# A change to a kernel

A Trainium2 kernel in raw Bass. Each change is traced through the code before it is run; then its result is given, and at the end why.

## The inputs

The reference program's inputs, by name, type and shape:

~~~text
r_x_dense: float32 [512, 13]
r_x_sparse: int32 [512, 26]
L0_rec_emb_tables: float32 [26, 12500, 32]
L0_rec_lin_tables: float32 [26, 12500]
L0_rec_W0: float32 [845, 1024]
L0_rec_b0: float32 [1024]
L0_rec_W1: float32 [1024, 512]
L0_rec_b1: float32 [512]
L0_rec_W2: float32 [512, 256]
L0_rec_b2: float32 [256]
L0_rec_Wout: float32 [256, 1]
L0_rec_bout: float32 [1]
~~~

## The kernel

This version passes the check below.

~~~python
from contextlib import ExitStack
import concourse.bass as bass
from concourse import mybir
ALU = mybir.AluOpType
ACT = mybir.ActivationFunctionType
AX = mybir.AxisListType
F32 = mybir.dt.float32
I32 = mybir.dt.int32
U8 = mybir.dt.uint8
P = 128
BLOCK = 32
BANK = 512
QUADS = 6
SLICES = QUADS + 1
TAIL_SLICE = QUADS
BLOCKS = 16
RING = 4
QUARTERS = P // BLOCK
BY_ROW = ((4, 5), (4, 9), (4, 13), (4, 15))
POOL_SHARE = {(4, 5): 64}
LOADED = 32
BATCHES = len(BY_ROW) * P // LOADED
SP_ROWS = [(64, 32)] + [(unit * P + a, n) for unit in range(1, 4) for a, n in ((0, 32), (32, 32), (64, 16))]
ACT_ROWS = {0: [(96, 16)], 1: [(112, 16)]}
ACT_ROWS |= {2 + n: [(P + n // 3 * P + 80 + n % 3 * 16, 16)] for n in range(9)}
def by_gather(q, b):
    return (q, b) not in BY_ROW or (q, b) in POOL_SHARE
def slice_order(b):
    early = [q for q in range(QUADS) if (q, b) in BY_ROW]
    return [TAIL_SLICE] + early + [q for q in range(QUADS) if q not in early]
def slices_before(b):
    return 1 + sum((q, b) in BY_ROW for q in range(QUADS))
def gather_order():
    order = [(TAIL_SLICE, 0)]
    for b in range(BLOCKS):
        if b % 2 == 1 and b != BLOCKS - 1:
            order.append((TAIL_SLICE, b // 2 + 1))
        order += [(q, b) for q in range(QUADS) if by_gather(q, b)]
    return order
def deepfm(nc, table, slots, single_slots, w0, w1, w2, dense_t, columns, spreads, out):
    rows, ROW = table.shape
    D = ROW - 1
    BATCH = out.shape[0]
    EXTRA = dense_t.shape[0]
    IN, H1 = w0.shape
    H2, H3 = w2.shape
    PAIR = P // 2
    TAIL = PAIR + EXTRA
    FEATURES = (IN - EXTRA) // D
    VOCAB = rows // FEATURES
    PAIRS = BLOCKS // 2
    GATHERS = slots.shape[2]
    ROW_BYTES = 4 * ROW
    FIRST = 2 * QUADS + 2
    M1, M2, M3 = H1 // P, H2 // P, H3 // P
    assert BATCH == BLOCKS * BLOCK and D == BLOCK and QUADS * P + TAIL == IN and H3 == 2 * P
    BOUT, SEL = 0, 1
    COLUMNS = columns.shape[1]
    with ExitStack() as ctx:
        def sb(name, shape, dt=F32):
            return ctx.enter_context(nc.sbuf_tensor(name, shape, dt))
        def ps(name, shape):
            return ctx.enter_context(nc.psum_tensor(name, shape, F32))
        def sem(name):
            return ctx.enter_context(nc.semaphore(name))
        slot = sb("slot", [P, 2, GATHERS], I32)
        wrap = sb("wrap", [P, GATHERS])
        wrapped = sb("wrapped", [P, GATHERS])
        low = sb("low", [P, GATHERS])
        row_id = sb("row_id", [P, GATHERS], I32)
        single_slot = sb("single_slot", [BATCHES, 3, LOADED], I32)
        single_wrap = sb("single_wrap", [BATCHES, LOADED])
        single_wrapped = sb("single_wrapped", [BATCHES, LOADED])
        single_low = sb("single_low", [BATCHES, LOADED])
        first_byte = sb("first_byte", [BATCHES, LOADED], I32)
        quad_rows = sb("quad_rows", [P, QUADS, BLOCKS, ROW])
        pair_rows = sb("pair_rows", [P, PAIRS, ROW])
        x_t = sb("x_t", [P, SLICES, BATCH])
        w0_sb = sb("w0_sb", [P, SLICES, H1])
        w1_sb = sb("w1_sb", [P, M1, H2])
        w2_sb = sb("w2_sb", [P, M2, H3])
        col = sb("col", [P, COLUMNS])
        weight = sb("weight", [P, 1])
        warm = sb("warm", [1, 1])
        quad_squares = sb("quad_squares", [P, BLOCKS, QUADS, D])
        pair_squares = sb("pair_squares", [P, PAIRS, D])
        quad_sq = sb("quad_sq", [P, BLOCKS])
        pair_sq = sb("pair_sq", [P, PAIRS])
        quad_lin = sb("quad_lin", [P, BLOCKS])
        part = sb("part", [P, BLOCKS])
        pair_part = sb("pair_part", [P, PAIRS])
        emb_sum = sb("emb_sum", [P, BATCH])
        spread = sb("spread", [P, (H3 + H2 + H3) // QUARTERS])
        zero_row = sb("zero_row", [1, P])
        r1 = sb("r1", [P, BLOCKS, H1 // QUARTERS])
        r2 = sb("r2", [P, BLOCKS, H2 // QUARTERS])
        h1_t = sb("h1_t", [P, BLOCKS, M1, BLOCK])
        h2_t = sb("h2_t", [P, BLOCKS, M2, BLOCK])
        r3 = sb("r3", [P, BLOCKS, H3 // QUARTERS])
        dnn = sb("dnn", [P, BLOCKS])
        s_sq = sb("s_sq", [P, BATCH])
        probs = sb("probs", [1, BATCH])
        ps1 = ps("ps1", [P, M1 // 2, 2, BANK // 2])
        ps2 = ps("ps2", [P, M2 // 2, 2, BANK // 2])
        ps3 = ps("ps3", [P, M3, BANK // 2])
        ps_row = ps("ps_row", [P, BANK])
        slot_loaded = [sem(f"slot_loaded{n}") for n in range(2)]
        single_slot_loaded = sem("single_slot_loaded")
        single_step = sem("single_step")
        first_bytes_ready = sem("first_bytes_ready")
        row_landed = [sem(f"row_landed{n}") for n in range(len(BY_ROW))]
        col_loaded = sem("col_loaded")
        dense_loaded = sem("dense_loaded")
        w0_loaded = [sem(f"w0_loaded{k}") for k in range(SLICES)]
        w1_loaded = [sem(f"w1_loaded{k}") for k in range(2)]
        w2_loaded = sem("w2_loaded")
        warm_set = sem("warm_set")
        id_step = sem("id_step")
        ids_ready = sem("ids_ready")
        stored = sem("stored")
        weight_set = sem("weight_set")
        zeroed = sem("zeroed")
        zero_row_set = sem("zero_row_set")
        spread_loaded = sem("spread_loaded")
        opened = sem("opened")
        l1_biased = sem("l1_biased")
        l2_biased = sem("l2_biased")
        pair_gathered = [sem(f"pair_gathered{n}") for n in range(BLOCKS // 2)]
        gathered = [[sem(f"gathered{b}_{q}") for q in range(QUADS)] for b in range(RING)]
        x_ready = [sem(f"x_ready{b}") for b in range(BLOCKS)]
        l0_done = sem("l0_done")
        r1_ready = sem("r1_ready")
        h1_t_ready = sem("h1_t_ready")
        l1_done = sem("l1_done")
        r2_ready = sem("r2_ready")
        h2_t_ready = sem("h2_t_ready")
        l2_done = sem("l2_done")
        dnn_ready = sem("dnn_ready")
        emb_step = sem("emb_step")
        emb_ready = sem("emb_ready")
        squares_ready = sem("squares_ready")
        lin_ready = sem("lin_ready")
        pair_part_ready = sem("pair_part_ready")
        part_ready = sem("part_ready")
        part_full = sem("part_full")
        s_done = sem("s_done")
        s_sq_ready = sem("s_sq_ready")
        logit_done = sem("logit_done")
        probs_ready = sem("probs_ready")
        l0_out = [[ps1[:, 2 * n + half, 0, 0:P] for half in range(2)] for n in range(2)]
        l1_out = ps2[:, 0, 0, 0:H2 // QUARTERS]
        l2_out = ps2[:, 1, 0, 0:H3 // QUARTERS]
        out_weight = spread[:, 0:H3 // QUARTERS]
        l1_bias = spread[:, H3 // QUARTERS:(H3 + H2) // QUARTERS]
        l2_bias = spread[:, (H3 + H2) // QUARTERS:]
        s_out = ps3[0:BLOCK, 0, 0:D]
        row_out = ps_row[0:1, 0:BLOCK]
        cols = [slice(b * BLOCK, (b + 1) * BLOCK) for b in range(BLOCKS)]
        block = ctx.enter_context(nc.Block())
        table_bytes = table.rearrange("a b -> (a b)").bitcast(U8)
        def fetch_rows(queue, engine, first, count):
            batch, at = divmod(first, LOADED)
            queue.wait_ge(first_bytes_ready, 1)
            _, bytes_ = nc.values_load_multi_w_load_instructions(
                first_byte[batch:batch + 1, at:at + count], engines=[engine], min_val=0,
                max_val=(rows - 1) * ROW_BYTES,
                skip_runtime_bounds_check_because="VectorE has clamped these rows into the table")
            for single, byte in enumerate(bytes_, first):
                unit, p = divmod(single, P)
                q, b = BY_ROW[unit]
                queue.dma_start(quad_rows[p:p + 1, q, b, :].bitcast(U8),
                                table_bytes[bass.ds(byte, ROW_BYTES)].rearrange("(a b) -> a b", a=1)
                                ).then_inc(row_landed[unit], 16)
        @block.sync
        def _(sp):
            sp.dma_start(slot[:, :, 0:FIRST], slots[:, :, 0:FIRST]).then_inc(slot_loaded[0], 16)
            sp.dma_start(single_slot[:], single_slots).then_inc(single_slot_loaded, 16)
            sp.dma_start(slot[:, :, FIRST:GATHERS], slots[:, :, FIRST:GATHERS]).then_inc(slot_loaded[1], 16)
            for first, count in SP_ROWS:
                fetch_rows(sp, mybir.EngineType.SP, first, count)
            whole = out.rearrange("(a b) -> a b", a=1)
            last = (BLOCKS - 1) * BLOCK
            sp.wait_ge(probs_ready, BLOCKS - 1)
            sp.dma_start(whole[:, 0:last], probs[:, 0:last]).then_inc(stored, 16)
            sp.wait_ge(probs_ready, BLOCKS)
            sp.dma_start(whole[:, last:], probs[:, last:]).then_inc(stored, 16)
            sp.wait_ge(stored, 32)
        @block.gpsimd
        def _(pool):
            def gather(done, dst, at, some=P):
                pool.indirect_dma_start(
                    out=dst[0:some], out_offset=None, in_=table,
                    in_offset=bass.IndirectOffsetOnAxis(ap=row_id[0:some, at:at + 1], axis=0),
                ).then_inc(done, 16)
            pool.wait_ge(ids_ready, 1)
            for at, (k, b) in enumerate(gather_order()):
                if at == FIRST:
                    pool.wait_ge(ids_ready, 2)
                if k == TAIL_SLICE:
                    gather(pair_gathered[b], pair_rows[:, b, :], at)
                else:
                    if k == 0 and b >= RING:
                        pool.wait_ge(x_ready[b - RING], SLICES)
                    gather(gathered[b % RING][k], quad_rows[:, k, b, :], at, POOL_SHARE.get((k, b), P))
        @block.vector
        def _(dve):
            nc.vector.memset(warm[:], 0.0).then_inc(warm_set, 1)
            nc.vector.memset(weight[:], 0.5).then_inc(weight_set, 1)
            nc.vector.memset(zero_row[:], 0.0).then_inc(zero_row_set, 1)
            def row_ids(piece, some):
                raw, row0 = slot[:, 0, some], slot[:, 1, some]
                dve.wait_ge(slot_loaded[piece], 16)
                nc.vector.tensor_scalar(wrap[:, some], raw, 0.0, float(VOCAB), ALU.is_lt, ALU.mult
                                        ).then_inc(id_step, 1)
                nc.vector.scalar_tensor_tensor(low[:, some], raw, float(VOCAB - 1), row0, ALU.min, ALU.add
                                               ).then_inc(id_step, 1)
                dve.wait_ge(id_step, 3 * piece + 2)
                nc.vector.tensor_tensor(wrapped[:, some], wrap[:, some], low[:, some], ALU.add
                                        ).then_inc(id_step, 1)
                dve.wait_ge(id_step, 3 * piece + 3)
                nc.vector.tensor_tensor(row_id[:, some], wrapped[:, some], row0, ALU.max).then_inc(ids_ready, 1)
            row_ids(0, slice(0, FIRST))
            raw, row0, byte0 = (single_slot[:, n, :] for n in range(3))
            dve.wait_ge(single_slot_loaded, 16)
            nc.vector.tensor_scalar(single_wrap[:], raw, 0.0, float(VOCAB), ALU.is_lt, ALU.mult).then_inc(single_step, 1)
            nc.vector.scalar_tensor_tensor(single_low[:], raw, float(VOCAB - 1), row0, ALU.min, ALU.add
                                           ).then_inc(single_step, 1)
            dve.wait_ge(single_step, 2)
            nc.vector.tensor_tensor(single_wrapped[:], single_wrap[:], single_low[:], ALU.add).then_inc(single_step, 1)
            dve.wait_ge(single_step, 3)
            nc.vector.scalar_tensor_tensor(first_byte[:], single_wrapped[:], float(ROW_BYTES), byte0, ALU.mult, ALU.max
                                           ).then_inc(first_bytes_ready, 1)
            row_ids(1, slice(FIRST, GATHERS))
            nc.vector.memset(s_sq[:], 0.0).then_inc(zeroed, 1)
            def turn_quads(n, places):
                for i in places:
                    q = slice_order(n)[i]
                    if (q, n) in BY_ROW:
                        dve.wait_ge(row_landed[BY_ROW.index((q, n))], (P - POOL_SHARE.get((q, n), 0)) * 16)
                    if by_gather(q, n):
                        before = sum(by_gather(q, b) for b in range(n % RING, n, RING))
                        dve.wait_ge(gathered[n % RING][q], before * 16 + 16)
                    nc.vector.transpose(x_t[:, q, cols[n]], quad_rows[:, q, n, 0:D]
                                        ).then_inc(x_ready[n], 1)
            def sum_block(n):
                dve.wait_ge(x_ready[n], SLICES)
                nc.vector.tensor_reduce(emb_sum[:, cols[n]],
                                        x_t[:, 0:QUADS, cols[n]].rearrange("p q b -> p b q"),
                                        AX.X, ALU.add).then_inc(emb_step, 1)
                nc.vector.tensor_reduce(quad_lin[:, n:n + 1], quad_rows[:, :, n:n + 1, D].rearrange("p q n -> p n q"),
                                        AX.X, ALU.add).then_inc(lin_ready, 1)
                dve.wait_ge(emb_step, n + 1)
                nc.vector.tensor_tensor(emb_sum[0:PAIR, cols[n]], emb_sum[0:PAIR, cols[n]],
                                        x_t[0:PAIR, TAIL_SLICE, cols[n]], ALU.add).then_inc(emb_ready, 1)
            def finish_part(n):
                half, pair = n % 2, n // 2
                rows_ = slice(half * PAIR, (half + 1) * PAIR)
                dve.wait_ge(lin_ready, n + 1)
                dve.wait_ge(squares_ready, n + 1)
                nc.vector.scalar_tensor_tensor(part[:, n:n + 1], quad_sq[:, n:n + 1], -0.5, quad_lin[:, n:n + 1],
                                               ALU.mult, ALU.add).then_inc(part_ready, 1)
                if half == 0:
                    nc.vector.scalar_tensor_tensor(pair_part[:, pair:pair + 1], pair_sq[:, pair:pair + 1], -0.5,
                                                   pair_rows[:, pair, D:D + 1], ALU.mult, ALU.add
                                                   ).then_inc(pair_part_ready, 1)
                dve.wait_ge(part_ready, n + 1)
                dve.wait_ge(pair_part_ready, n // 2 + 1)
                nc.vector.tensor_tensor(part[rows_, n:n + 1], part[rows_, n:n + 1], pair_part[rows_, pair:pair + 1],
                                        ALU.add).then_inc(part_full, 1)
            def turn_pair(n):
                dve.wait_ge(pair_gathered[n // 2], 16)
                for h in range(2):
                    nc.vector.transpose(x_t[0:PAIR, TAIL_SLICE, cols[n + h]],
                                        pair_rows[h * PAIR:(h + 1) * PAIR, n // 2, 0:D]
                                        ).then_inc(x_ready[n + h], 1)
            turn_pair(0)
            turn_quads(0, range(1, SLICES))
            dve.wait_ge(spread_loaded, 16)
            dve.wait_ge(opened, 2)
            nc.vector.tensor_copy(l1_out, l1_bias).then_inc(l1_biased, 1)
            nc.vector.tensor_copy(l2_out, l2_bias).then_inc(l2_biased, 1)
            for n in range(BLOCKS):
                more = n + 1 < BLOCKS
                for part_ in range(2):
                    dve.wait_ge(l0_done, 2 * n + part_ + 1)
                    nc.vector.tensor_scalar(r1[:, n, part_ * P:(part_ + 1) * P], l0_out[n % 2][part_], 0.0, None,
                                            ALU.max).then_inc(r1_ready, 1)
                    dve.wait_ge(r1_ready, 2 * n + part_ + 1)
                    nc.vector.transpose(h1_t[:, n, part_ * M1 // 2:(part_ + 1) * M1 // 2, :],
                                        r1[:, n, part_ * P:(part_ + 1) * P].rearrange("p (c i) -> p c i", i=BLOCK)
                                        ).then_inc(h1_t_ready, 1)
                if n > 0:
                    dve.wait_ge(dnn_ready, n)
                    nc.vector.tensor_copy(l2_out, l2_bias).then_inc(l2_biased, 1)
                    finish_part(n - 1)
                if more:
                    early = slices_before(n + 1)
                    if n % 2 == 0 and n + 2 < BLOCKS:
                        turn_pair(n + 2)
                    turn_quads(n + 1, range(1, early + 1))
                sum_block(n)
                if more:
                    turn_quads(n + 1, [early + 1])
                dve.wait_ge(l1_done, n + 1)
                nc.vector.tensor_scalar(r2[:, n, :], l1_out, 0.0, None, ALU.max).then_inc(r2_ready, 1)
                dve.wait_ge(r2_ready, n + 1)
                nc.vector.transpose(h2_t[:, n], r2[:, n, :].rearrange("p (c i) -> p c i", i=BLOCK)
                                    ).then_inc(h2_t_ready, 1)
                if more:
                    nc.vector.tensor_copy(l1_out, l1_bias).then_inc(l1_biased, 1)
                    turn_quads(n + 1, [early + 2])
                else:
                    finish_part(n)
                dve.wait_ge(l2_done, n + 1)
                nc.vector.scalar_tensor_tensor(r3[:, n, :], l2_out, 0.0, out_weight, ALU.max, ALU.mult,
                                               accum_out=dnn[:, n:n + 1]).then_inc(dnn_ready, 1)
                if more:
                    turn_quads(n + 1, range(early + 3, SLICES))
        @block.tensor
        def _(pe):
            def quarter(weights, j):
                return weights.rearrange("p (c j i) -> p j c i", j=QUARTERS, i=BLOCK)[:, j]
            def in_quarter(ps_, j):
                return ps_[j * BLOCK:(j + 1) * BLOCK, :].rearrange("p (c i) -> p c i", i=BLOCK)
            def l0_slices(n, places):
                for i in places:
                    k = slice_order(n)[i]
                    rows_ = TAIL if k == TAIL_SLICE else P
                    if n == 0:
                        pe.wait_ge(w0_loaded[k], 16)
                    pe.wait_ge(x_ready[n], i + 1)
                    for half in range(2):
                        some = slice(half * M1 // 2, (half + 1) * M1 // 2)
                        for j in range(QUARTERS):
                            mm = nc.tensor.matmul(in_quarter(l0_out[n % 2][half], j), x_t[0:rows_, k, cols[n]],
                                                  quarter(w0_sb[0:rows_, k, :], j)[:, some],
                                                  start=(i == 0), stop=(i == SLICES - 1), skip_group_check=True)
                        if i == SLICES - 1:
                            mm.then_inc(l0_done, 1)
            def open_sums():
                pe.wait_ge(zero_row_set, 1)
                for out_ in (l1_out, l2_out):
                    width = out_.shape[1]
                    for j in range(QUARTERS):
                        mm = nc.tensor.matmul(out_[j * BLOCK:(j + 1) * BLOCK, :], zero_row[:, 0:BLOCK],
                                              zero_row[:, 0:width], start=True, stop=False, skip_group_check=True)
                    mm.then_inc(opened, 1)
            def l1_all(n):
                pe.wait_ge(l1_biased, n + 1)
                for c in range(M1):
                    if c % (M1 // 2) == 0:
                        if n == 0:
                            pe.wait_ge(w1_loaded[c // (M1 // 2)], 16)
                        pe.wait_ge(h1_t_ready, 2 * n + c // (M1 // 2) + 1)
                    for j in range(QUARTERS):
                        mm = nc.tensor.matmul(in_quarter(l1_out, j), h1_t[:, n, c, :],
                                              quarter(w1_sb[:, c, :], j), start=False, stop=(c == M1 - 1),
                                              skip_group_check=True)
                mm.then_inc(l1_done, 1)
            def l2_all(n):
                pe.wait_ge(l2_biased, n + 1)
                if n == 0:
                    pe.wait_ge(w2_loaded, 16)
                pe.wait_ge(h2_t_ready, n + 1)
                for c in range(M2):
                    for j in range(QUARTERS):
                        mm = nc.tensor.matmul(in_quarter(l2_out, j), h2_t[:, n, c, :],
                                              quarter(w2_sb[:, c, :], j), start=False, stop=(c == M2 - 1),
                                              skip_group_check=True)
                mm.then_inc(l2_done, 1)
            def sum_features(n):
                pe.wait_ge(emb_ready, n + 1)
                nc.tensor.matmul(s_out, col[:, SEL:SEL + BLOCK], emb_sum[:, cols[n]], start=True, stop=True
                                 ).then_inc(s_done, 1)
            def logits(n):
                if n > 0:
                    pe.wait_ge(probs_ready, n)
                pe.wait_ge(part_full, n + 1)
                nc.tensor.matmul(row_out, part[:, n:n + 1], col[:, SEL:SEL + BLOCK],
                                 start=True, stop=False, skip_group_check=True)
                pe.wait_ge(s_sq_ready, n + 1)
                nc.tensor.matmul(row_out, weight[:], s_sq[:, cols[n]], start=False, stop=False,
                                 skip_group_check=True)
                pe.wait_ge(dnn_ready, n + 1)
                nc.tensor.matmul(row_out, dnn[:, n:n + 1], col[:, SEL:SEL + BLOCK],
                                 start=False, stop=True, skip_group_check=True).then_inc(logit_done, 1)
            open_sums()
            pe.wait_ge(dense_loaded, 16)
            pe.wait_ge(col_loaded, 16)
            pe.wait_ge(weight_set, 1)
            l0_slices(0, range(SLICES))
            for n in range(BLOCKS):
                more = n + 1 < BLOCKS
                early = slices_before(n + 1)
                if more:
                    l0_slices(n + 1, range(early))
                l1_all(n)
                if more:
                    l0_slices(n + 1, range(early, early + 2))
                if n > 0:
                    logits(n - 1)
                sum_features(n)
                l2_all(n)
                if more:
                    l0_slices(n + 1, range(early + 2, SLICES))
            logits(BLOCKS - 1)
        @block.scalar
        def _(act):
            act.wait_ge(slot_loaded[0], 16)
            act.dma_start(x_t[PAIR:TAIL, TAIL_SLICE, :], dense_t).then_inc(dense_loaded, 16)
            act.dma_start(w0_sb[0:TAIL, TAIL_SLICE, :], w0[QUADS * P:IN, :]).then_inc(w0_loaded[TAIL_SLICE], 16)
            act.dma_start(col[:], columns).then_inc(col_loaded, 16)
            for k in range(QUADS):
                act.dma_start(w0_sb[:, k, :], w0[k * P:k * P + P, :]).then_inc(w0_loaded[k], 16)
            act.dma_start(spread[:], spreads).then_inc(spread_loaded, 16)
            w1_rows = w1.rearrange("(m p) n -> p m n", p=P)
            half = M1 // 2
            for n in range(2):
                act.dma_start(w1_sb[:, n * half:(n + 1) * half, :], w1_rows[:, n * half:(n + 1) * half, :]
                              ).then_inc(w1_loaded[n], 16)
            act.dma_start(w2_sb[:], w2.rearrange("(m p) n -> p m n", p=P)).then_inc(w2_loaded, 16)
            def sigmoid(n):
                act.wait_ge(logit_done, n + 1)
                nc.scalar.activation(probs[:, cols[n]], row_out, ACT.Sigmoid,
                                     bias=col[0:1, BOUT:BOUT + 1]).then_inc(probs_ready, 1)
            act.wait_ge(warm_set, 1)
            nc.scalar.activation(warm[:], warm[:], ACT.Sigmoid)
            act.wait_ge(col_loaded, 16)
            for n in range(BLOCKS):
                act.wait_ge(x_ready[n], SLICES)
                if n % 2 == 0:
                    nc.scalar.activation(pair_squares[:, n // 2, :], pair_rows[:, n // 2, 0:D], ACT.Square,
                                         accum_out=pair_sq[:, n // 2:n // 2 + 1])
                nc.scalar.activation(quad_squares[:, n], quad_rows[:, :, n, 0:D], ACT.Square,
                                     accum_out=quad_sq[:, n:n + 1]).then_inc(squares_ready, 1)
                if n == 0:
                    for first, count in ACT_ROWS.get(n, []):
                        fetch_rows(act, mybir.EngineType.Activation, first, count)
                    act.wait_ge(zeroed, 1)
                else:
                    sigmoid(n - 1)
                act.wait_ge(s_done, n + 1)
                nc.scalar.activation(s_sq[0:BLOCK, cols[n]], s_out, ACT.Square).then_inc(s_sq_ready, 1)
                for first, count in ACT_ROWS.get(n, []) if n > 0 else []:
                    fetch_rows(act, mybir.EngineType.Activation, first, count)
            sigmoid(BLOCKS - 1)
def kernel(r_x_dense, r_x_sparse, L0_rec_emb_tables, L0_rec_lin_tables, L0_rec_W0, L0_rec_b0,
           L0_rec_W1, L0_rec_b1, L0_rec_W2, L0_rec_b2, L0_rec_Wout, L0_rec_bout):
    import numpy as np
    import concourse.bacc as bacc
    from concourse.bass_utils import run_bass_kernel_spmd
    emb, lin = np.asarray(L0_rec_emb_tables), np.asarray(L0_rec_lin_tables)
    features, vocab, d = emb.shape
    batch = r_x_sparse.shape[0]
    per_quad = P // BLOCK
    blocks = batch // BLOCK
    table = np.concatenate([emb, lin[:, :, None]], axis=2).reshape(features * vocab, d + 1)
    def gather_slots(x):
        x = x.reshape(blocks, BLOCK, features).transpose(0, 2, 1)
        columns = []
        for k, b in gather_order():
            if k == TAIL_SLICE:
                columns.append(x[2 * b:2 * b + 2, QUADS * per_quad:, :].reshape(P))
            else:
                columns.append(x[b, k * per_quad:(k + 1) * per_quad, :].reshape(P))
        return np.stack(columns, axis=1)
    first_row = np.broadcast_to(np.arange(0, features * vocab, vocab, dtype=np.int32), (batch, features))
    slots = np.stack([gather_slots(np.asarray(r_x_sparse)), gather_slots(first_row)], axis=1)
    def by_row(x):
        x = x.reshape(blocks, BLOCK, features).transpose(0, 2, 1)
        return np.concatenate([x[b, q * per_quad:(q + 1) * per_quad, :].reshape(P) for q, b in BY_ROW])
    row_bytes = 4 * (d + 1)
    single_slots = np.stack([by_row(np.asarray(r_x_sparse)).reshape(BATCHES, LOADED),
                             by_row(first_row).reshape(BATCHES, LOADED),
                             by_row(first_row * np.int32(row_bytes)).reshape(BATCHES, LOADED)], axis=1)
    def spread(x):
        return np.repeat(np.asarray(x).reshape(-1, per_quad, BLOCK).transpose(1, 0, 2).reshape(per_quad, -1), BLOCK, axis=0)
    bout = np.broadcast_to(np.asarray(L0_rec_bout).reshape(1, 1), (P, 1))
    sel = np.tile(np.eye(BLOCK, dtype=np.float32), (per_quad, per_quad))
    columns = np.concatenate([bout, sel], axis=1)
    dense = np.asarray(r_x_dense)
    arrays = {
        "table": table, "slots": slots, "single_slots": single_slots,
        "w0": np.concatenate([np.asarray(L0_rec_W0), np.asarray(L0_rec_b0)[None, :]], axis=0),
        "w1": np.asarray(L0_rec_W1), "w2": np.asarray(L0_rec_W2),
        "dense_t": np.concatenate([dense.T, np.ones((1, batch), dense.dtype)], axis=0), "columns": columns,
        "spreads": np.concatenate([spread(L0_rec_Wout), spread(L0_rec_b1), spread(L0_rec_b2)], axis=1),
    }
    arrays = {k: np.ascontiguousarray(a) for k, a in arrays.items()}
    nc = bacc.Bacc("TRN2", target_bir_lowering=False, num_devices=1)
    args = [nc.dram_tensor(k, a.shape, mybir.dt.from_np(a.dtype), kind="ExternalInput").ap()
            for k, a in arrays.items()]
    out = nc.dram_tensor("out", (batch,), F32, kind="ExternalOutput").ap()
    deepfm(nc, *args, out)
    r = run_bass_kernel_spmd(nc, [arrays], core_ids=[0])
    return r.results[0]["out"]
~~~

## The check

Each version is built for the chip and then run in the instruction-level simulator with its race detector on. The run must end, and the outputs must be finite and agree with the reference within bounds. A version can fail by a data race, a semaphore race, a deadlock, NaN or inf, wrong values, a read of memory that it has not written, or a refusal by the build. The simulator fills memory that was never written with NaN and refuses most reads of bytes that still belong to an earlier tile.

## Change 1, to the kernel above

~~~diff
--- before.py
+++ after.py
@@ -29,13 +29,13 @@
     early = [q for q in range(QUADS) if (q, b) in BY_ROW]
     return [TAIL_SLICE] + early + [q for q in range(QUADS) if q not in early]
 def slices_before(b):
-    return 1 + sum((q, b) in BY_ROW for q in range(QUADS))
+    return 1 + sum(not by_gather(q, b) for q in range(QUADS))
 def gather_order():
     order = [(TAIL_SLICE, 0)]
     for b in range(BLOCKS):
         if b % 2 == 1 and b != BLOCKS - 1:
             order.append((TAIL_SLICE, b // 2 + 1))
-        order += [(q, b) for q in range(QUADS) if by_gather(q, b)]
+        order += [(q, b) for q in slice_order(b)[1:] if by_gather(q, b)]
     return order
 def deepfm(nc, table, slots, single_slots, w0, w1, w2, dense_t, columns, spreads, out):
     rows, ROW = table.shape
@@ -199,7 +199,7 @@
                 if k == TAIL_SLICE:
                     gather(pair_gathered[b], pair_rows[:, b, :], at)
                 else:
-                    if k == 0 and b >= RING:
+                    if b >= RING and k == next(q for q in slice_order(b)[1:] if by_gather(q, b)):
                         pool.wait_ge(x_ready[b - RING], SLICES)
                     gather(gathered[b % RING][k], quad_rows[:, k, b, :], at, POOL_SHARE.get((k, b), P))
         @block.vector
~~~

### Trace

1. The diff, hunk by hunk.
- `slices_before(b)` now counts units with `not by_gather(q, b)`. It steers how the `turn_quads` and `l0_slices` places are split.
- `gather_order()` walks `slice_order(b)[1:]` instead of `range(QUADS)`. It fixes the columns of `slots`/`row_id` and the Pool issue order.
- The Pool guard `k == 0 and b >= RING` becomes "first gathered slice of block b". It touches `x_ready[b - RING]` and `gathered[b % RING][k]`.

2. Values of `slices_before`. `by_gather` is false for (4,9), (4,13), (4,15) and true for (4,5), which is in `POOL_SHARE`. Blocks 9, 13, 15 still give 2, and block 5 falls from 2 to 1. At n = 15 the PE computes `slices_before(16)` = 1, used only under `more`.

3. Is every place of block 5 still turned exactly once? At n = 4, early = 1: places [1], [2], [3], then `range(4, 7)`. That is 1..6, with place 0 from `turn_pair(4)` at n = 2. On the PE: `range(1)`, `range(1, 3)`, `range(3, 7)`, all seven places. Block 9 with early = 2 gives 1,2 / 3 / 4 / 5,6, as before. Coverage closes.

4. Can the new split of block 5 deadlock DVE against PE? At n = 4 the PE does place 0 (`x_ready[5]` >= 1, met since n = 2), then `l1_all(4)`, then places 1 and 2, needing `x_ready[5]` >= 3. DVE turns place 1, runs `sum_block(4)`, turns place 2 under `turn_quads(n + 1, [early + 1])`, and only then waits `l1_done` 5. None of those turns waits on the PE. `logits(3)` needs `part_full` 4, from `finish_part(3)` earlier in the same DVE trip; `sum_features(4)` needs `emb_ready` 5, already issued. `l2_all(4)` needs `h2_t_ready` 5, which follows `l1_done` 5. DVE turns place 3 before waiting `l2_done`, and the PE needs place 3 only after `l2_all(4)`. No cycle.

5. Do the slices match the counts? `slice_order(5)` = [6, 4, 0, 1, 2, 3, 5] on both engines. The PE's `pe.wait_ge(x_ready[n], i + 1)` for i = 1 reads slice 4, the second increment; i = 2 reads slice 0, the third. All increments of `x_ready[5]` come from DVE transposes, a strict FIFO queue. Accumulation still opens at `i == 0` and closes at `i == 6`.

6. Gather order. Block 0: (6,0), then 0..5; block 1: (6,1), then 0..5; 14 entries, equal to `FIRST` = 2*6+2, so the `ids_ready` 2 wait still stands before entry 14. Block 5: (6,3), then 4, 0, 1, 2, 3, 5. Blocks 9, 13, 15 filter slice 4 out: 0, 1, 2, 3, 5. The total is unchanged, so `GATHERS` and `row_id` keep their shape.
Could host columns and Pool columns part? `gather_slots` iterates the same `gather_order()` for both ids and first rows, and Pool takes `at` from `enumerate(gather_order())`. They move together. The (4,5) gather still uses `row_id[0:64, at]`, partitions 0..63; SP fills 64..95 and ACT 96..127, disjoint.

7. Semaphore reuse is the sharp point: had the guard stayed at k == 0, the (4,5) gather would increment `gathered[1][4]` before any wait on block 1. With the new line, at b = 5 `next(...)` yields 4, so `pool.wait_ge(x_ready[1], 7)` precedes that gather. `x_ready[1]` = 7 implies DVE passed `gathered[1][4]` >= 16 for block 1. Block 5 then waits `before*16 + 16` = 32. At b = 4, 6, 9, 13, 15 the first gathered slice is 0, so the guard stands ahead of each whole group. In block 9 it waits `x_ready[5]`, complete only after every block 5 wait. `gathered[1][4]` gets no later increment. The suspicion closes.

8. Can Pool's earlier wait stall for ever? `x_ready[1]` fills during DVE trip n = 0, needing gathers of blocks 0 and 1 and pair 0, all issued earlier. DVE next needs block 5 at n = 4. Block 9's guard needs `x_ready[5]`, filled in trip 4, while its gathers are needed at trip 8. Pair 5, issued before block 9's guard, is needed at n = 8 in `turn_pair(10)`.

9. Row fetches for unit 0: DVE needs `row_landed[0]` >= 64*16 = 1024 at n = 4, place 1, as formerly. SP brings 32 rows, ACT 16 at trip 0 and 16 at trip 1. ACT trip 1 needs `x_ready[1]`, `logit_done` 1 and `s_done` 2, all supplied by trips DVE and PE have left by then.

10. PSUM: block 5 opens `l0_out[1]` at PE trip 4; DVE read block 3 from it before `h2_t_ready` 4, on which `l2_all(3)` waited. The moved slice 0 matmuls land after `l1_all(4)` in banks of `ps1`, while DVE then touches `ps2` and reads only `l0_out[0]`. No same-bank meeting.

11. Weighing: no fault was found. The riskiest new access is the early gather of (4,5) with its increment of `gathered[1][4]`; the guard `k == next(q for q in slice_order(b)[1:] if by_gather(q, b))` closes it. The forecast is that the check is passed.

Verdict before the run: it passes the check (chance of passing: 96 in 100).

### Result

The version passed the check. It also gave the right result on a Trainium2 chip.

## Why change 1 passed

A near version failed with a semaphore race:

~~~text
SemaphoreRace: DVE (I-1446) waits for semaphore $146 gathered1_0 >= 32, which can be met by Pool (I-1009) (incremented it to 32) and also by Pool (I-1087) (incremented it to 48): on hardware the wait may pass after either.
~~~

From that version to this one:

~~~diff
--- before.py
+++ after.py
@@ -200,5 +200,5 @@
                     gather(pair_gathered[b], pair_rows[:, b, :], at)
                 else:
-                    if k == slice_order(b)[1] and b >= RING:
+                    if b >= RING and k == next(q for q in slice_order(b)[1:] if by_gather(q, b)):
                         pool.wait_ge(x_ready[b - RING], SLICES)
                     gather(gathered[b % RING][k], quad_rows[:, k, b, :], at, POOL_SHARE.get((k, b), P))
~~~

The delicate place is the ring of `gathered` semaphores. Blocks 1, 5, 9 and 13 share `gathered[1][k]`, so a gather's increment must be ordered after the DVE's wait for the earlier block, or after the increments that this wait counted. The wait on `x_ready[b - RING]` for `SLICES` secures this only if it stands before the block's first gather.

The near version tested `k == slice_order(b)[1]`. For block 9, `slice_order(9)` is [6, 4, 0, 1, 2, 3, 5], so its entry 1 is slice 4. But (4, 9) is fetched by row and never appears in `gather_order()`, so the guard never fired for block 9. Block 5's gather of slice 0 brings `gathered[1][0]` to 32, and block 9's brings it to 48 with no wait on `x_ready[5]`. The message names exactly these values. By the same code the guard was also skipped for blocks 13 and 15.

The passing line takes the first slice for which `by_gather(q, b)` holds: 0 for block 9, and 4 for block 5, where hunk 1 now issues (4, 5) first. In the kernel before the change, `k == 0` was enough because `range(QUADS)` put slice 0 first and slice 0 is always gathered. The message states the race rule; the code supplies the guard.

The trace in hindsight. The forecast was right. Step 7 decided it: it took the guard at block 5 as slice 4 and at blocks 9, 13 and 15 as slice 0, which is what the near version missed. It tested a leftover `k == 0` instead of the near version's test, yet its block 9 check covers the failing pair.

Step 10 is false in "The moved slice 0 matmuls". In block 5 slice 0 is place 2, and it stood after `l1_all(4)` before the change too. The slices that moved are 4, from before `l1_all(4)` to after it, and 1, from before `l2_all(4)` to after it. All still write `l0_out[1]`.

The pass settles the doubts about deadlock and gather columns in steps 4, 6 and 8.

To carry over. When a ring-reuse wait is issued only at one chosen item of a group, check for every group that this item is really in the issued list and comes first, especially where the issue order or a filter on that list changes.
